# A change to a kernel

A Trainium2 kernel in raw Bass. Each change is traced through the code before it is run; then its result is given, and at the end why.

## The inputs

The reference program's inputs, by name, type and shape:

~~~text
L0_attn_x: float32 [2, 2048, 256]
L0_attn_Wq: float32 [256, 256]
L0_attn_bq: float32 [256]
L0_attn_Wk: float32 [256, 256]
L0_attn_bk: float32 [256]
L0_attn_Wv: float32 [256, 256]
L0_attn_bv: float32 [256]
L0_attn_Wo: float32 [256, 256]
L0_attn_bo: float32 [256]
L0_ffn_w1: float32 [8, 256, 128]
L0_ffn_b1: float32 [8, 128]
L0_ffn_w2: float32 [8, 128, 256]
L0_ffn_b2: float32 [8, 256]
L0_ffn_centroids: float32 [8, 256]
L0_ffn_w_route: float32 [8, 256]
L0_c: float32 [2, 256]
L0_wmod: float32 [256, 1536]
~~~

## The kernel

This version passes the check below. Parts that the changes do not touch are left out, as marked.

~~~python
import math
import concourse.bass as bass
from concourse import mybir
from contextlib import ExitStack
F32 = mybir.dt.float32
F32R = mybir.dt.float32r
ALU = mybir.AluOpType
ACT = mybir.ActivationFunctionType
AXX = mybir.AxisListType.X
P = 128
LN_EPS = 1e-5
DEN_EPS = 1e-6
NORM_EPS2 = 1e-24
GATE_MIN = 0.25
class Unit:
    def __init__(self, it, h, n_units, per_batch):
        self.it, self.h, self.n_units, self.per_batch = it, h, n_units, per_batch
    def plus(self, d):
        k = self.h + d
        return Unit(self.it + k // 2 if k // 2 else self.it, k % 2, self.n_units, self.per_batch)
    def __bool__(self):
        return not isinstance(self.it, int) or 0 <= 2 * self.it + self.h < self.n_units
    def nth(self, i):
        return isinstance(self.it, int) and 2 * self.it + self.h == i
    def count(self, n=1, c=0):
        return self.it * (2 * n) + (self.h * n + c)
    def tile(self, t):
        return self.it * 4 + (2 * self.h + t)
    def batch(self):
        return self.it // (self.per_batch // 2)
def wait(eng, sem, value):
    if isinstance(value, int) and value <= 0:
# ... lines 33 to 42 stand in the diff
    S, E = x.shape
    B = cT.shape[1]
    NE, _, HID = w1.shape
    NC = E // P
    NT = S // P
    NU = NT // 2
    UPB = NU // B
# ... lines 50 to 54 left out
    with ctx:
        def sb(name, shape, dt=F32):
            return ctx.enter_context(nc.sbuf_tensor(name, shape, dt))
        def skip(name, n_bytes):
            sb(name, [P, n_bytes // 4])
        def sem(name):
            return ctx.enter_context(nc.semaphore(name))
        def unit(u):
            return Unit(u // 2, u % 2, NU, UPB)
# ... lines 64 to 71 left out
        x_sb = sb("x_sb", [P, NT, E])
        q_sb = sb("q_sb", [P, NT, E])
        ident = sb("ident", [P, P])
        ones_r = sb("ones_r", [P, P], F32R)
        ones_f = ones_r[:, :].bitcast(F32)
# ... lines 77 to 86 left out
        early = sb("early", [P, NC * 6 * E])
        wmod_sb = early[:, :].rearrange("p (c n) -> p c n", c=NC)
        qz = early[:, 0:2 * E].rearrange("p (t e) -> p t e", t=2)
        wv_sb = early[:, 2 * E:4 * E].rearrange("p (c n) -> p c n", c=NC)
        kv_b = early[:, 4 * E:5 * E].rearrange("p (c n) -> p c n", c=NC)
# ... lines 92 to 99 stand in the diff
        mod_row = sb("mod_row", [P, B, 5, E])
        hid_pair = sb("hid_pair", [P, 2, NP * 4 * P], F32R)
# ... lines 102 to 130 stand in the diff
        w2_raw = w_raw[:, NE:2 * NE, :]
# ... lines 132 to 136 left out
        b2_r = sb("b2_r", [P, E], F32R)
# ... lines 138 to 142 left out
        SLOTS = 4
# ... lines 144 to 149 left out
        nat = sb("nat", [P, SLOTS, 2, E])
        nat_e = sb("nat_e", [P, 2, E])
        tr_f = sb("tr_f", [P, 2, NC, 2 * P])
        skip("ahead_of_tr", 192)
        tr_hi = sb("tr_hi", [P, 3, NC, 2 * P], F32R)
        tr_lo = sb("tr_lo", [P, 3, NC, 2 * P], F32R)
# ... lines 156 to 162 stand in the diff
        z = sb("z", [P, 2, NH])
# ... lines 164 to 173 left out
        gT_f = sb("gT_f", [4 * NE, 2, 2 * P])
        gT_r = sb("gT_r", [P, 2, 2 * P], F32R)
        bank = [ctx.enter_context(nc.psum_tensor(f"bank{i}", [P, 512], F32)) for i in range(8)]
# ... lines 177 to 182 stand in the diff
        scratch = bank[1][:, 2 * P + 8 * NE:]
        logit, second_of, g_sel = (
            scratch[:, 2 * i * NE:2 * (i + 1) * NE].rearrange("p (t e) -> p t e", t=2) for i in range(3))
        d_c = sem("d_c"); d_wmod = [sem(f"d_wmod{k}") for k in range(3)]; d_qk = [sem(f"d_qk{c}") for c in range(NC)]
# ... lines 187 to 199 left out
        w_hi_done = sem("w_hi_done"); w_hi_end = sem("w_hi_end"); w_ready = sem("w_ready")
# ... lines 201 to 211 stand in the diff
        e_st = sem("e_st"); e_stats = sem("e_stats"); e_eps = sem("e_eps"); e_pow = sem("e_pow")
# ... lines 213 to 223 left out
        def wait_alone(eng, met, on, value):
            wait(eng, on, value)
            if not isinstance(value, int):
                eng.sem_inc(met, 1)
# ... lines 228 to 233 left out
        def gated(p):
# ... lines 235 to 242 stand in the diff
            return any(u.nth(j) for j in range(2, 5))
        def weight_rows(i, part):
            if isinstance(i, int) and i >= NE:
                return w2_parts[part][:, i - NE:i - NE + 1, :]
            return w1_parts[part][:, bass.ds(i, 1), :]
        def slot_of(u):
            return u.count() % SLOTS
        def rstd_call(u):
# ... lines 251 to 261 stand in the diff
            return bank[1] if u.nth(0) else bank[0]
# ... lines 263 to 269 left out
        def _(sp):
# ... lines 271 to 276 left out
            def load_wmod(k):
                cols_k = slice(k * 2 * E, (k + 1) * 2 * E)
                sp.dma_start(wmod_sb[:, :, cols_k], wmod_chunks[:, :, cols_k]).then_inc(d_wmod[k], 16)
            load_x(0, 0)
            load_wmod(0)
            for c in range(NC):
# ... lines 283 to 288 stand in the diff
            load_x(1, 1)
            sp.dma_start(w1_raw[:, 0, :, :], w1[:, 0:P, :].rearrange("e p j -> p e j")).then_inc(d_w, 16)
# ... lines 291 to 299 stand in the diff
            sp.dma_start(mod_row[:, :, 4, :], mod_dram[:, 4, :].partition_broadcast(P)).then_inc(bo_got, 16)
            sp.wait_ge(modrow_step, 5)
            for g, k in enumerate(MOD_ROWS):
                sp.dma_start(mod_dram[:, k, :], mod_of[32 * g:32 * g + B, :]).then_inc(mod_put, 16)
# ... lines 304 to 309 stand in the diff
                             x_sb[:, bass.ds(u.tile(0), 2), :]).then_inc(y_out[u.h], 16)
            def put_gates(u):
                wait(sp, e_gT, u.count(1, 1))
                sp.dma_start(g_dram[u.h, :, :], gT_f[0:NE, u.h, :]).then_inc(g_put, 16)
# ... lines 314 to 336 left out
        def _(pool):
            gp = nc.gpsimd
# ... lines 339 to 348 left out
            pool.wait_ge(const_step, 4)
# ... lines 350 to 356 stand in the diff
                if not eps_made:
                    gp.tensor_scalar(neg_mean[:, of, :], mv[:, of, :, 0], -1.0, None, ALU.mult)
                    gp.tensor_scalar(var_eps[:, of, :], mv[:, of, :, 1], LN_EPS, None, ALU.add).then_inc(eps, 1)
                wait(pool, eps, made)
                gp.tensor_tensor(rstd[:, of, :], var_eps[:, of, :], halves, ALU.pow).then_inc(power, 1)
                wait(pool, power, made)
                gp.tensor_tensor(neg_mr[:, of, :], neg_mean[:, of, :], rstd[:, of, :], ALU.mult).then_inc(done, 1)
            def rstd_a(u, n=1):
                wait(pool, a_stats, u.count(1, n))
                wait(pool, a_xn, u.count(1, n - SLOTS))
# ... lines 367 to 390 stand in the diff
                gp.tensor_tensor(xt, xt, of_batch(mod_row[:, :, 4, :], u.batch()).to_broadcast([P, 2, E]), ALU.add)\
                  .then_inc(a_bo, 1)
            def step_a(u):
                if u.nth(UPB + 6):
# ... lines 395 to 406 stand in the diff
                    make_prod(unit(0))
# ... lines 408 to 513 left out
            for u in range(1, NU):
                step_a(unit(u))
                if u == UPB - 2:
# ... lines 517 to 536 stand in the diff
            ac.activation(bqk_r[0:1, :], bqk_raw[0:1, :], ACT.Copy).then_inc(bqk_ready, 1)
            def normalise(u):
# ... lines 539 to 561 stand in the diff
            def negative_part(u, t):
                wait(act, a_qk, u.count(2, t + 1))
                ac.activation(e_sb[:, t, :], bank[2 + t][:, :], ACT.Relu, scale=-1.0).then_inc(a_neg, 1)
            def exp_qk(u, t):
                wait(act, a_neg, u.count(2, t + 1))
                ac.activation(e_sb[:, t, :], e_sb[:, t, :], ACT.Exp, scale=-1.0).then_inc(a_exp, 1)
            def keep_ksum_kv():
                act.wait_ge(f_ksum, B)
# ... lines 570 to 583 stand in the diff
            def hi_o(u):
# ... lines 585 to 605 left out
            def square(u):
                wait(act, e_h, u.count(1, 1))
                wait(act, e_rn, u.count(1, -1))
                for t in range(2):
                    ac.activation(xn[:, t, :], nat_e[:, t, :], ACT.Square,
                                  accum_out=h_n2[:, u.h, t:t + 1]).then_inc(e_sq, 1)
# ... lines 612 to 624 stand in the diff
                    hi_e(unit(0))
# ... lines 626 to 629 left out
                if u.nth(UPB + 6):
# ... lines 631 to 636 stand in the diff
                    cast_weights(u.count(1, 1))
# ... lines 638 to 647 left out
            for c, (tp_done, hf, hi) in enumerate(((a_tp_first, a_hf_first, a_hi_first), (a_tp, a_hf, a_hi))):
                act.wait_ge(tp_done, 1)
                ac.activation(tr_f[:, 0, c, :], bank[5 + c][:, 0:2 * P], ACT.Identity,
                              bias=mod_col[:, c, 0:1], scale=mod_col[:, 2 + c, 0:1]).then_inc(hf, 1)
# ... lines 652 to 657 stand in the diff
                    ac.activation(b2_t, b2_raw, ACT.Copy).then_inc(b2_split, 1)
                    act.wait_ge(warm_done, 1)
                else:
                    rows = slice(32 * (part - 1), 32 * (part - 1) + NE)
# ... lines 662 to 678 left out
            def step_e(u):
# ... lines 680 to 683 left out
# ... lines 684 to 690 stand in the diff
# ... lines 691 to 726 left out
        def _(pe):
            te = nc.tensor
            def mm3(out_ap, l_hi, l_lo, r_hi, r_lo, start, stop, shared=False):
                te.matmul(out_ap, l_hi, r_hi, start=start, stop=False, skip_group_check=shared)
                te.matmul(out_ap, l_hi, r_lo, start=False, stop=False, skip_group_check=shared)
                return te.matmul(out_ap, l_lo, r_hi, start=False, stop=stop, skip_group_check=shared)
# ... lines 733 to 739 left out
            def tp_first():
                pe.wait_ge(a_xn, 1)
                for c, done in enumerate((a_tp_first, a_tp)):
                    for t in range(2):
                        last = te.transpose(bank[5 + c][:, t * P:(t + 1) * P], nat[:, 0, t, c * P:(c + 1) * P], ident[:, :])
# ... lines 745 to 756 stand in the diff
                    if u.nth(0) and t == 0:
                        pe.wait_ge(a_hi if c else a_hi_first, 1)
                        pe.wait_ge(qk_ready, c + 1)
                        for w in (wqk_hi, wqk_lo):
                            te.matmul(bank[2][:, :], tr_hi[:, 0, c, 0:P], w[:, c, :], start=(c == 0 and w is wqk_hi), stop=False)
# ... lines 762 to 769 stand in the diff
                te.matmul(bank[2 + t][:, :], ones_r[:, :], bqk_r[:, :], start=False, stop=True).then_inc(a_qk, 1)
# ... lines 771 to 776 stand in the diff
                                         k_sb[:, u.h, t, :], start=(first_of_batch and t == 0 and c == 0),
# ... lines 778 to 790 stand in the diff
                    attend(unit(1))
# ... lines 792 to 797 stand in the diff
# ... lines 798 to 808 left out
                if u.plus(-1):
# ... lines 810 to 817 stand in the diff
                for c in range(NC):
                    last = te.matmul(bank[0][:, k * B:(k + 1) * B], wmod_sb[:, c, k * P:(k + 1) * P],
                                     c_silu[:, c, :], start=(c == 0), stop=(c == NC - 1))
# ... lines 821 to 833 stand in the diff
# ... lines 834 to 837 left out
            def sum_centroids():
                pe.wait_ge(cent_sq_ready, 1)
                pe.wait_ge(modcol_ready, 1)
                for c in range(NC):
                    last = te.matmul(bank[0][:, 0:NE], ones_f, cent_sq[:, c, :], start=(c == 0), stop=(c == NC - 1))
# ... lines 843 to 853 stand in the diff
# ... lines 854 to 863 left out
            def attend(u):
# ... lines 865 to 870 left out
                for t in range(2):
                    tok = slice(t * P, (t + 1) * P)
                    to = bank[0][:, t * E:(t + 1) * E]
# ... lines 874 to 882 left out
            def route(u):
# ... lines 884 to 891 left out
            def first(u, p):
# ... lines 893 to 897 left out
                if u.nth(0) and p == 0:
# ... lines 899 to 905 stand in the diff
                    for c in range(NC):
                        last = mm3(to, w1_hi[:, c, e, :], w1_lo[:, c, e, :], tr_hi[:, h, c, :], tr_lo[:, h, c, :],
                                   c == 0, c == NC - 1)
                last.then_inc(e_f1, 1)
            def second(u, p):
# ... lines 911 to 918 left out
                for t in range(2):
                    tok = slice(t * P, (t + 1) * P)
                    to = sums(u, t)
# ... lines 922 to 999 left out
        def _(dve):
# ... lines 1001 to 1029 left out
            def split_a(u):
                h = u.h
# ... lines 1032 to 1037 stand in the diff
            dve.wait_ge(c_exp_ready, 1)
            ve.tensor_scalar(c_den[:, :, :], c_exp[:, :, :], 1.0, None, ALU.add).then_inc(silu_step, 1)
            ve.bn_stats(stats[:, 0, 1, :], x_sb[:, 1, :]).then_inc(a_st, 1)
# ... lines 1041 to 1055 left out
            stats_a(u0.plus(1))
# ... lines 1057 to 1062 stand in the diff
            dve.wait_ge(d_small, 16 * N_SMALL)
            TT(cent_sq[:, :, :], route_raw[:, :, 0:NE], route_raw[:, :, 0:NE], ALU.mult).then_inc(cent_sq_ready, 1)
# ... lines 1065 to 1083 left out
            def mod_rows_read():
                dve.wait_ge(modrow_done, 1)
                ve.tensor_scalar(gate_sign, gates, 0.0, 2.0, ALU.is_ge, ALU.mult).then_inc(modrow_step, 1)
                for g in (2, 3):
                    rows = slice(32 * g, 32 * g + B)
# ... lines 1089 to 1098 left out
            def bias_o():
                dve.wait_ge(modrow_step, 5)
                TT(ga_bo, bo_raw, mod_of[0:B, :], ALU.mult).then_inc(bo_ready, 1)
            def feature_map(u, t):
                h = u.h
# ... lines 1104 to 1150 stand in the diff
                by_chunk = product[:, :].rearrange(chunks, c=NC)
                TT(by_chunk, by_chunk, mod_row[:, b:b + 1, 0, :].to_broadcast([P, NC, E]), ALU.mult).then_inc(f_m_read, 1)
# ... lines 1153 to 1259 left out
            def step_e(u):
# ... lines 1261 to 1303 left out
                if u and not at_end(u):
# ... lines 1305 to 1314 stand in the diff
            def ahead_of_norm(u):
# ... lines 1316 to 1318 left out
            def step_a(u):
# ... lines 1320 to 1323 left out
                if any(u.nth(j) for j in range(UPB + 5, UPB + 8)):
# ... lines 1325 to 1336 stand in the diff
                    add_attention(unit(1))
# ... lines 1338 to 1348 stand in the diff
                if u.nth(UPB + 4):
# ... lines 1350 to 1356 left out
                    modulate_e(unit(0))
# ... lines 1358 to 1365 stand in the diff
                    mod_rows_clip()
# ... lines 1367 to 1381 left out
def kernel(**inputs):
# ... lines 1383 to 1386 left out
    B, S, E = a["attn_x"].shape
    route = np.concatenate([a["ffn_centroids"].T, a["ffn_w_route"].T], axis=1)
# ... lines 1389 to 1396 stand in the diff
        "b2": np.concatenate([a["ffn_b2"], a["ffn_b2"]]),
        "cT": a["c"].T,
# ... lines 1399 to 1410 left out
~~~

## The check

Each version is built for the chip and then run in the instruction-level simulator with its race detector on. The run must end, and the outputs must be finite and agree with the reference within bounds. A version can fail by a data race, a semaphore race, a deadlock, NaN or inf, wrong values, a read of memory that it has not written, or a refusal by the build. The simulator fills memory that was never written with NaN and refuses most reads of bytes that still belong to an earlier tile. The race detector takes semaphore waits and drains, with what follows from them, as order. Queue order serves between TensorE's matmuls and transposes, except in the row-tile case below; on another engine it does not order a compute instruction's write after an earlier compute instruction's read, whatever the distance. It also counts as data races, when nothing orders them, two engines on one PSUM bank and 32-partition quadrant, reads included; two matmuls from different row tiles of one tiling mode into one bank and quadrant; and two Pool instructions in which different Q7 cores both read or both write the same 16 partitions, the cores being counted from each operand's start partition. A wait on an engine's compute instruction covers its earlier compute instructions. Most reads of SBUF or PSUM bytes last written under another tensor's name are refused, padding included.

## Change 1, to the kernel above

~~~diff
--- before.py
+++ after.py
@@ -33,10 +33,10 @@
         return
     eng.wait_ge(sem, value)
 HALVES = (0, 64)
-WARM = (24, 6)
+WARM = 24
 N_SMALL = 3
 MOD_ROWS = (0, 3, 1, 2)
-IN_HALVES = 8
+PLAIN = 3
 SINGLE_POWERS = 8
 BO_STEPS = (6, 8, 8, 10, 14, 15)
 def adaln_block(nc, x, wqkvT, rows, cols, woT, w1, w2, b2, cT, wmod, out):
@@ -92,8 +92,9 @@
         kv_m = early[:, 5 * E:6 * E].rearrange("p (c n) -> p c n", c=NC)
         n_prod = 2 * NH * (D + 1)
         prod = early[:, 6 * E:6 * E + n_prod].rearrange("p (k d) -> p k d", d=D + 1)
-        xk_sb = early[:, 6 * E + n_prod:6 * E + n_prod + NC * NC * (P + B)].rearrange(
-            "p (c k n) -> p c k n", c=NC, k=NC)
+        xk_sb = early[:, 6 * E + n_prod:6 * E + n_prod + NC * E].rearrange("p (c n) -> p c n", c=NC)
+        last_scaled_row = early[:, 0:2 * E]
+        wv_first = early[:, 4 * E:6 * E].rearrange("p (c n) -> p c n", c=NC)
         Z_AHEAD = 5
         z_ahead = early[:, 11 * E - Z_AHEAD * 2 * NH:11 * E].rearrange("p (u t h) -> p u t h", u=Z_AHEAD, t=2)
         mod_col = sb("mod_col", [P, 4, B])
@@ -102,29 +103,30 @@
         hid_hi, hid_lo = (hid_pair[:, i, :].rearrange("p (s j n) -> p s j n", s=NP, j=2) for i in range(2))
         setup_r = hid_pair[:, :, :].rearrange("p i n -> p (i n)")
         n_qk = NC * 2 * E
-        wqk_hi, wqk_lo = (setup_r[:, i * n_qk:(i + 1) * n_qk].rearrange("p (c n) -> p c n", c=NC) for i in range(2))
-        wqk_raw = q_sb[:, 0:NC * 2, :].rearrange("p (c k) e -> p c (k e)", c=NC)
+        wqk_parts = [setup_r[:, i * n_qk:(i + 1) * n_qk].rearrange("p (c n) -> p c n", c=NC) for i in range(4)]
+        wqk_hi, wqk_lo = wqk_parts[0:2]
+        fold_parts = [wqk_parts[2:4], wqk_parts[0:2]]
+        wqk_raw = q_sb[:, 12:12 + NC * 2, :].rearrange("p (c k) e -> p c (k e)", c=NC)
         m_hi = sb("m_hi", [P, B, NC, E], F32R)
         m_lo = sb("m_lo", [P, B, NC, E], F32R)
         skip("ahead_of_qz", 64)
         qz_hi = sb("qz_hi", [P, NC, E], F32R)
         qz_lo = sb("qz_lo", [P, NC, E], F32R)
         hid_g = sb("hid_g", [P, 2, 2, 2 * P])
-        k_sum = hid_g
+        last_row = hid_g[:, :, :, :].rearrange("p s j n -> p (s j n)")[:, 0:3 * E]
         g_bc = sb("g_bc", [P, NP, 2, 2 * P])
         setup_f = g_bc[:, :, :, :].rearrange("p s j n -> p (s j n)")
         bqk_raw, bo_raw = setup_f[0:33, 0:2 * E], setup_f[0:B, 2 * E:3 * E]
         b2_raw = setup_f[0:NE, 3 * E:4 * E]
         mod_of = setup_f[:, 4 * E:5 * E]
-        bqk_t = setup_r[0:33, 2 * n_qk:2 * n_qk + 2 * E]
-        b2_t = setup_r[0:NE, 2 * n_qk + 2 * E:2 * n_qk + 3 * E]
+        b2_t = setup_f[0:NE, 5 * E:6 * E].bitcast(F32R)
+        bqk_t = setup_f[0:33, 6 * E:8 * E].bitcast(F32R)
         gate_sign, gate_abs, gate_size = (q_sb[0:64, 8 + k, :] for k in range(3))
         skip("ahead_of_bqk", 128)
         bqk_r = sb("bqk_r", [P, 2 * E], F32R)
         cols_sb = sb("cols_sb", [P, NC * 2 * NE + NC + NE])
         route_raw = cols_sb[:, 0:NC * 2 * NE].rearrange("p (c n) -> p c n", c=NC)
-        bv_sb = cols_sb[:, NC * 2 * NE:NC * 2 * NE + NC]
-        b1_sb = cols_sb[:, NC * 2 * NE + NC:]
+        b1_sb = cols_sb[:, NC * 2 * NE:NC * 2 * NE + NE]
         wo_sb = sb("wo_sb", [P, NC, E])
         w_raw = q_sb[:, NT - 2 * NE:NT, :]
         w1_raw = w_raw[:, 0:NE, :].rearrange("p (c g) (k j) -> p c (g k) j", c=NC, k=E // HID)
@@ -156,7 +158,7 @@
         e_sb = sb("e_sb", [P, 2, 2 * E])
         k_sb = sb("k_sb", [P, 2, 2, E])
         y_g = k_sb[:, 1, :, :]
-        bv_all = sb("bv_all", [P, NC, B])
+        last_scale = sb("last_scale", [P, NC * B])
         ksum_row = sb("ksum_row", [P, B, E])
         ga_bo = ksum_row[0:B, 0, :]
         den = sb("den", [P, 2, NH])
@@ -177,6 +179,9 @@
         chunks = "p (c n) -> p c n"
         mod_dram = nc.dram_tensor("mod_dram", (B, 5, E), F32, kind="Internal").ap()
         g_dram = nc.dram_tensor("g_dram", (2, NE, 2 * P), F32, kind="Internal").ap()
+        folded = [q_sb[:, 4:4 + NC * 2, :].rearrange("p (c k) e -> p c (k e)", c=NC), tr_f.rearrange("p h c n -> p h (c n)")]
+        c_sum = nat_e[0:B, :, :].rearrange("p t e -> p (t e)")
+        cv_sum, bv_raw = gT_f[0:B, 0, :], gT_f[0:B, 1, :]
         xn = bank[7][:, :].rearrange("p (t e) -> p t e", t=2)
         lgT = bank[1][0:4 * NE, 0:2 * P]
         lg = bank[1][:, 2 * P:2 * P + 8 * NE].rearrange("p (t k) -> p t k", t=2)
@@ -201,11 +206,16 @@
         a_bo = sem("a_bo")
         bqk_step = sem("bqk_step"); qk_hi_end = sem("qk_hi_end"); bqk_ready = sem("bqk_ready")
         a_st = sem("a_st"); a_eps = sem("a_eps"); a_stats = sem("a_stats"); a_pow = sem("a_pow"); a_rstd = sem("a_rstd")
+        a_one = sem("a_one"); t_lo = sem("t_lo"); d_last = sem("d_last"); d_bv = sem("d_bv")
+        c_made = sem("c_made"); c_kept = sem("c_kept"); scale_made = sem("scale_made")
+        scale_kept = sem("scale_kept"); row_scaled = sem("row_scaled"); folded_made = sem("folded_made")
+        fold_hi = sem("fold_hi"); fold_lo = sem("fold_lo"); d_fold = [sem(f"d_fold{b}") for b in range(B)]
+        cv_made = sem("cv_made"); cv_kept = sem("cv_kept"); v_row = sem("v_row"); v_folded = sem("v_folded"); d_vfold = sem("d_vfold")
         a_tp_first = sem("a_tp_first"); a_hf_first = sem("a_hf_first"); a_hi_first = sem("a_hi_first")
-        a_xn = sem("a_xn"); a_tp = sem("a_tp"); a_hf = sem("a_hf"); a_hi = sem("a_hi"); a_hi_end = sem("a_hi_end"); a_lo = sem("a_lo")
+        a_xn = sem("a_xn"); a_tp = sem("a_tp"); a_hf = sem("a_hf"); a_hi = sem("a_hi"); a_lo = sem("a_lo")
         a_qk = sem("a_qk"); a_exp = sem("a_exp"); a_neg = sem("a_neg")
-        a_fm = sem("a_fm"); a_kst = sem("a_kst"); a_kv = sem("a_kv"); f_acc = sem("f_acc"); f_shift = sem("f_shift"); f_kvt = sem("f_kvt"); f_bv = sem("f_bv")
-        f_ksum = sem("f_ksum"); f_ksrow = sem("f_ksrow"); f_step = sem("f_step"); f_kvm = sem("f_kvm")
+        a_fm = sem("a_fm"); a_kv = sem("a_kv"); f_acc = sem("f_acc"); f_kvt = sem("f_kvt")
+        f_ksum = sem("f_ksum"); f_ksrow = sem("f_ksrow"); f_kvm = sem("f_kvm")
         f_m = sem("f_m"); f_m_hi = sem("f_m_hi"); f_m_read = sem("f_m_read"); f_ready = sem("f_ready")
         o_prod = sem("o_prod"); o_den = sem("o_den"); o_z = sem("o_z"); o_qz = sem("o_qz"); o_tp = sem("o_tp")
         o_hi = sem("o_hi"); o_lo = sem("o_lo"); o_y = sem("o_y"); o_x1 = sem("o_x1")
@@ -235,8 +245,10 @@
             return bank[2 + p][:, :] if p == NP - 1 else hid_g[:, p % 2, :, :].rearrange("p j n -> p (j n)")
         def sums(u, t):
             return bank[7 * t][:, 0:E] if u.nth(NU - 1) else bank[6][:, t * E:(t + 1) * E]
-        def cast_late(u):
-            return any(u.nth(j) for j in range(UPB + 1, NU))
+        def plain(u):
+            return any(u.nth(j) for j in range(PLAIN))
+        def weights_of(u):
+            return wqk_parts[0:2] if plain(u) else fold_parts[u.batch()]
         def weights_late(u):
             return any(u.nth(j) for j in range(UPB + 1, UPB + 4))
         def weights_ahead(u):
@@ -251,11 +263,13 @@
             return u if u < SINGLE_POWERS else SINGLE_POWERS + (u - SINGLE_POWERS) // 2
         def lo_calls(u, t=1):
             k = u.count()
-            return 2 * k + t + 1 if k < IN_HALVES else IN_HALVES + k + 1
+            return (a_lo, 2 * k + t + 1) if k < PLAIN else (t_lo, k + 1 - PLAIN)
         def xk_bank(b):
             return bank[6 if b else 4][:, :]
         def kvt(b, c):
-            return bank[6][:, E + c * P:E + (c + 1) * P] if b else bank[1][:, c * (P + B):(c + 1) * (P + B)]
+            return bank[6][:, E + c * P:E + (c + 1) * P] if b else bank[1][:, c * P:(c + 1) * P]
+        def last_feature(n):
+            return ident[:, P - 1:P].to_broadcast([P, n])
         def z_of(u):
             return next((z_ahead[:, j, :, :] for j in range(Z_AHEAD) if u.nth(j)), z[:, :, :])
         def norm_bank(u):
@@ -283,6 +297,7 @@
                 sp.dma_start(wqk_raw[:, c, :], wqkvT[c * P:(c + 1) * P, 0:2 * E]).then_inc(d_qk[c], 16)
                 if c == 0:
                     load_x(0, 1)
+            sp.dma_start(last_row, wqkvT[E - 1, :].partition_broadcast(P)).then_inc(d_last, 16)
             load_wmod(1)
             load_wmod(2)
             load_x(1, 0)
@@ -291,9 +306,15 @@
             sp.dma_start(w1_raw[:, 1, :, :], w1[:, P:2 * P, :].rearrange("e p j -> p e j")).then_inc(d_w, 16)
             sp.dma_start(w2_raw, w2.rearrange("e p d -> p e d")).then_inc(d_w, 16)
             sp.dma_start(wo_sb[:, :, :], woT.rearrange("(c p) n -> p c n", p=P)).then_inc(d_wo, 16)
+            def put_rows(b):
+                sp.wait_ge(c_kept, 1)
+                sp.wait_ge(folded_made, NC * (b + 1))
+                sp.dma_start(folded[b][P - 1:P, 1, :], c_sum[b:b + 1, :]).then_inc(d_fold[b], 16)
             for it in range(2, NU // 2):
                 load_x(it, 0)
                 load_x(it, 1)
+                if it == 2:
+                    put_rows(0)
             sp.wait_ge(bo_ready, 1)
             sp.dma_start(mod_dram[:, 4, :], ga_bo).then_inc(bo_put, 16)
             sp.wait_ge(bo_put, 16)
@@ -304,6 +325,11 @@
             sp.wait_ge(mod_put, 16 * len(MOD_ROWS))
             sp.dma_start(mod_row[:, :, 0:4, :], mod_dram[:, 0:4, :].partition_broadcast(P)).then_inc(mod_got, 16)
             sp.dma_start(wv_sb, wqkvT[:, 2 * E:3 * E].rearrange("(c p) n -> p c n", p=P)).then_inc(d_wv, 16)
+            put_rows(1)
+            sp.wait_ge(cv_kept, 1)
+            sp.wait_ge(v_folded, B)
+            for b, to in enumerate((wv_first, wv_sb)):
+                sp.dma_start(to[P - 1:P, 1, :], cv_sum[b:b + 1, :]).then_inc(d_vfold, 16)
             def store(u):
                 wait(sp, e_y, u.count(1, 1))
                 sp.dma_start(out_tiles[:, bass.ds(u.tile(0), 2), :],
@@ -350,7 +376,10 @@
             gp.affine_select(out=heads, in_=heads, compare_op=ALU.is_ge, fill=0.0,
                              base=D - 1, pattern=[[D, P // D], [0, D]], channel_multiplier=-1)\
               .then_inc(const_ready, 1)
-            gp.memset(k_sum[:, :, :, :], 0.0).then_inc(a_kst, 1)
+            gp.memset(nat[:, PLAIN, :, E - 1:E], 1.0).then_inc(a_one, 1)
+            def one_for_last(u):
+                wait(pool, a_tp, u.count(1, 1))
+                gp.memset(nat[:, slot_of(u), :, E - 1:E], 1.0).then_inc(a_one, 1)
             def make_rstd(made, i, n, eps, power, done, eps_made=False):
                 of = slice(i, i + n)
                 halves = minus_half[:, 0:2 * n].rearrange("p (i t) -> p i t", t=2)
@@ -367,24 +396,23 @@
                 make_rstd(rstd_call(u.count()) + 1, slot_of(u), n, a_eps, a_pow, a_rstd)
             def split_lo(u):
                 h = u.h
-                if cast_late(u):
-                    wait(pool, a_hi_end, u.count(1, 1) - (UPB + 1))
-                else:
-                    wait(pool, a_hi, u.count(1, 1))
+                wait(pool, a_hi, u.count(1, 1))
                 wait(pool, a_qk, u.count(2, -2))
-                for t in range(2) if u.count() < IN_HALVES else (None,):
-                    tok = slice(None) if t is None else slice(t * P, (t + 1) * P)
+                for t in range(2):
+                    tok = slice(t * P, (t + 1) * P)
                     gp.tensor_tensor(tr_lo[:, h, :, tok], tr_f[:, h, :, tok], tr_hi[:, h, :, tok].bitcast(F32),
                                      ALU.subtract).then_inc(a_lo, 1)
+            def low_folded(b, c):
+                pool.wait_ge(fold_hi, NC * b + c + 1)
+                gp.tensor_tensor(fold_parts[b][1][:, c, :], folded[b][:, c, :], fold_parts[b][0][:, c, :].bitcast(F32),
+                                 ALU.subtract).then_inc(fold_lo, 1)
             def split_weights_lo(i):
-                pool.wait_ge(w_hi_end, i + 1)
+                if i < 3 or UPB + 1 <= i <= UPB + 3:
+                    pool.wait_ge(w_hi_end, i + 1 if i < 3 else 3 + i - UPB)
+                else:
+                    pool.wait_ge(w_hi_done, i + 1 - 3 - 3 * (i > UPB + 3))
                 gp.tensor_tensor(weight_rows(i, 1), w_raw[:, i:i + 1, :], weight_rows(i, 0).bitcast(F32), ALU.subtract)\
                   .then_inc(w_ready, 1)
-            def add_ksum(u):
-                b = u.batch()
-                wait(pool, a_fm, u.count(2, 2))
-                wait_alone(pool, met_g, a_kst, u.count(1, 1))
-                gp.tensor_tensor(k_sum[:, b, :, :], k_sum[:, b, :, :], k_sb[:, u.h, :, :], ALU.add).then_inc(a_kst, 1)
             def add_bo(u):
                 wait_alone(pool, met_g, a_xn, u.count(1, 1))
                 xt = x_sb[:, bass.ds(u.tile(0), 2), :]
@@ -395,12 +423,20 @@
                     rstd_e(unit(0))
                 if any(u.nth(j) for j in range(SINGLE_POWERS - 2)):
                     rstd_a(u.plus(2))
-                if u.plus(1):
+                if plain(u):
+                    one_for_last(u)
+                if plain(u.plus(1)):
                     split_lo(u.plus(1))
-                if u.plus(-1):
-                    add_ksum(u.plus(-1))
+                if u.nth(1):
+                    for c in range(NC):
+                        low_folded(0, c)
+                if u.nth(5):
+                    for c in range(NC):
+                        low_folded(1, c)
                 if weights_ahead(u):
                     split_weights_lo(u.count(1, -2))
+                if u.plus(-3):
+                    split_weights_lo(u.count())
                 if u.nth(UPB + 2):
                     pool.wait_ge(f_ksrow, 1)
                     gp.memset(prod[:, :, D:D + 1], DEN_EPS)
@@ -517,20 +553,20 @@
                     normalise_centroids()
             norm_e(u0)
             make_qz(unit(2))
-            add_ksum(unit(NU - 1))
             pipeline(gp, step_e, -1, 6, NU - 6)
         @block.scalar
         def _(act):
             ac = nc.scalar
             act.dma_start(c_sb[:, :, :], cT.rearrange("(c p) b -> p c b", p=P)).then_inc(d_c, 16)
-            act.dma_start(bqk_raw[0:1, :], rows[:, 0:2 * E]).then_inc(d_bias, 16)
+            act.dma_start(bqk_raw[0:B, :], rows[0, 0:2 * E].partition_broadcast(B)).then_inc(d_bias, 16)
             act.dma_start(bqk_raw[32:33, :], rows[:, 0:2 * E]).then_inc(d_bias, 16)
             act.wait_ge(d_c, 16)
             ac.activation(c_exp[:, :, :], c_sb[:, :, :], ACT.Exp, scale=-1.0).then_inc(c_exp_ready, 1)
-            small = [(bo_raw, rows[0, 2 * E:3 * E].partition_broadcast(B)), (cols_sb[:, :], cols), (b2_raw, b2[0:NE, :])]
+            small = [(bo_raw, rows[0, 2 * E:3 * E].partition_broadcast(B)), (cols_sb[:, 0:NC * 2 * NE + NE], cols), (b2_raw, b2[0:NE, :])]
             assert len(small) == N_SMALL
             for to, of in small:
                 act.dma_start(to, of).then_inc(d_small, 16)
+            act.dma_start(bv_raw, rows[0, 3 * E:4 * E].partition_broadcast(B)).then_inc(d_bv, 16)
             act.wait_ge(zero_rows, 1)
             act.wait_ge(d_bias, 32)
             ac.activation(bqk_t[32:33, :], bqk_raw[32:33, :], ACT.Copy).then_inc(bqk_step, 1)
@@ -539,23 +575,42 @@
                 i = slot_of(u)
                 wait(act, a_rstd, rstd_call(u.count()) + 1)
                 wait(act, a_kv, u.count(1, 1 - SLOTS))
+                n = E if plain(u) else E - 1
                 for t in range(2):
-                    last = ac.activation(nat[:, i, t, :], x_sb[:, u.tile(t), :], ACT.Identity,
+                    last = ac.activation(nat[:, i, t, 0:n], x_sb[:, u.tile(t), 0:n], ACT.Identity,
                                          bias=neg_mr[:, i, t:t + 1], scale=rstd[:, i, t:t + 1])
                 last.then_inc(a_xn, 1)
             def modulate(u, b):
                 wait(act, a_tp, u.count(1, 1))
                 if u.plus(-2):
-                    wait(act, a_lo, lo_calls(u.plus(-2)))
+                    wait(act, *lo_calls(u.plus(-2)))
                 tp = bank[5][:, :].rearrange(chunks, c=NC)
                 for c in range(NC):
                     last = ac.activation(tr_f[:, u.h, c, :], tp[:, c, :], ACT.Identity,
                                          bias=of_batch(mod_col[:, c, :], b), scale=of_batch(mod_col[:, 2 + c, :], b))
                 last.then_inc(a_hf, 1)
-            def cast_activations(u):
-                wait(act, a_hf, u.count(1, 1))
+            def cast_transposed(u):
+                wait(act, a_tp, u.count(1, 1))
                 wait(act, a_qk, u.count(2, -2))
-                ac.activation(tr_hi[:, u.h, :, :], tr_f[:, u.h, :, :], ACT.Copy).then_inc(a_hi_end, 1)
+                ac.activation(tr_hi[:, u.h, :, :].rearrange("p c n -> p (c n)"), bank[5][:, :], ACT.Copy).then_inc(a_hi, 1)
+            def scale_last_row(b):
+                act.wait_ge(d_last, 16)
+                act.wait_ge(scale_kept, 1)
+                wait(act, folded_made, NC * b)
+                ac.activation(last_scaled_row, last_row[:, 0:2 * E], ACT.Identity,
+                              scale=last_scale[:, b:b + 1]).then_inc(row_scaled, 1)
+            def scale_last_value_row():
+                act.wait_ge(folded_made, NC * B)
+                for b in range(B):
+                    last = ac.activation(last_scaled_row[:, b * E:(b + 1) * E], last_row[:, 2 * E:3 * E], ACT.Identity,
+                                         scale=last_scale[:, b:b + 1])
+                last.then_inc(v_row, 1)
+            def cast_folded(b, c):
+                act.wait_ge(folded_made, NC * b + c + 1)
+                if c == NC - 1:
+                    act.wait_ge(d_fold[b], 16)
+                wait(act, a_qk, 2 * PLAIN * b)
+                ac.activation(fold_parts[b][0][:, c, :], folded[b][:, c, :], ACT.Copy).then_inc(fold_hi, 1)
             def cast_weights(i):
                 act.wait_ge(d_w, 48)
                 ac.activation(weight_rows(i, 0), w_raw[:, i:i + 1, :], ACT.Copy).then_inc(w_hi_end, 1)
@@ -570,14 +625,11 @@
                 act.wait_ge(f_kvt, NC * B)
                 ac.activation(ksum_row[:, 1, :], bank[6][:, 0:E], ACT.Copy)
                 ac.activation(kv_b[:, :, :].rearrange("p c n -> p (c n)"), bank[6][:, E:2 * E], ACT.Copy).then_inc(f_ksrow, 1)
-            def scale_xk(b):
+            def keep_xk(b):
                 act.wait_ge(a_kv, UPB * (b + 1))
-                wait(act, f_kvm, b)
-                for c in range(NC):
-                    last = ac.activation(xk_sb[:, c, :, 0:P],
-                                         xk_bank(b)[:, c * E:(c + 1) * E].rearrange("p (k n) -> p k n", k=NC), ACT.Identity,
-                                         scale=mod_col[:, 2 + c, b:b + 1])
-                last.then_inc(f_acc, 1)
+                wait(act, f_ksum, b)
+                wait(act, f_kvt, NC * b)
+                ac.activation(xk_sb[:, :, :].rearrange("p c n -> p (c n)"), xk_bank(b), ACT.Copy).then_inc(f_acc, 1)
             def hi_m(b, product):
                 act.wait_ge(f_m_read, b + 1)
                 ac.activation(m_hi[:, b, :, :].rearrange("p c n -> p (c n)"), product[:, :], ACT.Copy).then_inc(f_m_hi, 1)
@@ -612,13 +664,13 @@
             def step_a(u):
                 if u.nth(UPB + 4):
                     hi_m(0, bank[1])
+                if u.nth(UPB + 1):
+                    keep_xk(0)
                 negative_part(u, 0)
-                if u.nth(UPB + 1):
-                    scale_xk(0)
-                if u.plus(1):
+                if plain(u.plus(1)):
                     modulate(u.plus(1), u.plus(1).batch())
-                if u.plus(1) and cast_late(u.plus(1)):
-                    cast_activations(u.plus(1))
+                elif u.plus(1):
+                    cast_transposed(u.plus(1))
                 exp_qk(u, 0)
                 if u.nth(NU - 1):
                     square(unit(0))
@@ -631,6 +683,16 @@
                     hi_o(unit(1))
                 if u.plus(2):
                     normalise(u.plus(2))
+                if u.nth(1):
+                    for c in range(NC):
+                        cast_folded(0, c)
+                if u.nth(3):
+                    scale_last_row(1)
+                if u.nth(5):
+                    for c in range(NC):
+                        cast_folded(1, c)
+                if u.nth(6):
+                    scale_last_value_row()
                 if u.nth(UPB + 4):
                     hi_o(unit(0))
                 if u.plus(1) and weights_late(u.plus(1)):
@@ -652,6 +714,7 @@
                 act.wait_ge(hf, 1)
                 ac.activation(tr_hi[:, 0, c, :], tr_f[:, 0, c, :], ACT.Copy).then_inc(hi, 1)
             normalise(u0.plus(1))
+            scale_last_row(0)
             def split_b2_hi(part):
                 if part == 0:
                     act.wait_ge(d_small, 16 * N_SMALL)
@@ -684,7 +747,7 @@
                 if u.nth(0):
                     keep_ksum_kv()
                 if u.nth(-1):
-                    scale_xk(1)
+                    keep_xk(1)
                 if u.plus(3):
                     hi_o(u.plus(3))
                 if u:
@@ -745,12 +808,20 @@
                     last.then_inc(done, 1)
             def tp_a(u):
                 wait(pe, a_xn, u.count(1, 1))
-                wait(pe, a_hf, u.count(1, 0))
+                if plain(u.plus(-1)):
+                    wait(pe, a_hf, u.count(1, 0))
+                else:
+                    wait(pe, *lo_calls(u.plus(-1)))
+                if u.nth(PLAIN):
+                    pe.wait_ge(a_one, 1)
                 transposes(nat[:, slot_of(u), :, :], bank[5]).then_inc(a_tp, 1)
             def qk(u, t):
                 h = u.h
                 if not u.nth(0) or t:
-                    wait(pe, a_lo, lo_calls(u, t))
+                    wait(pe, *lo_calls(u, t))
+                if t == 0 and (u.nth(PLAIN) or u.nth(UPB)):
+                    pe.wait_ge(fold_lo, NC * (u.batch() + 1))
+                w_hi, w_lo = weights_of(u)
                 tok = slice(t * P, (t + 1) * P)
                 wait(pe, a_fm, u.count(2, t - 1))
                 for c in range(NC):
@@ -762,8 +833,12 @@
                         pe.wait_ge(a_lo, c + 1)
                         te.matmul(bank[2][:, :], tr_lo[:, 0, c, 0:P], wqk_hi[:, c, :], start=False, stop=False)
                         continue
-                    mm3(bank[2 + t][:, :], tr_hi[:, h, c, tok], tr_lo[:, h, c, tok],
-                        wqk_hi[:, c, :], wqk_lo[:, c, :], c == 0, False)
+                    last = mm3(bank[2 + t][:, :], tr_hi[:, h, c, tok], tr_lo[:, h, c, tok],
+                        w_hi[:, c, :], w_lo[:, c, :], c == 0, not plain(u) and c == NC - 1)
+                    if not plain(u) and c == NC - 1:
+                        last.then_inc(a_qk, 1)
+                if not plain(u):
+                    return
                 if u.nth(0) and t == 0:
                     pe.wait_ge(ones_ready, 1)
                     pe.wait_ge(bqk_ready, 2)
@@ -771,6 +846,8 @@
             def xk(u):
                 b, first_of_batch, last_of_batch = u.batch(), u.nth(0) or u.nth(UPB), u.nth(UPB - 1) or u.nth(NU - 1)
                 wait(pe, a_fm, u.count(2, 2))
+                if plain(u):
+                    wait(pe, a_one, u.count(1, 2))
                 for t in range(2):
                     for c in range(NC):
                         last = te.matmul(xk_bank(b)[:, c * E:(c + 1) * E], nat[:, slot_of(u), t, c * P:(c + 1) * P],
@@ -778,13 +855,19 @@
                                          stop=(last_of_batch and t == 1), skip_group_check=True)
                 last.then_inc(a_kv, 1)
             def kv_of(b, c):
-                pe.wait_ge(d_wv, 16)
+                pe.wait_ge(d_vfold, 16 * B)
                 pe.wait_ge(f_acc, b + 1)
-                pe.wait_ge(f_shift, 1)
+                values = wv_sb if b else wv_first
                 for k in range(NC):
-                    last = te.matmul(kvt(b, c), wv_sb[:, k, c * P:(c + 1) * P], xk_sb[:, k, c, 0:P if b else P + B],
+                    last = te.matmul(kvt(b, c), values[:, k, c * P:(c + 1) * P], xk_sb[:, k, c * P:(c + 1) * P],
                                      start=(k == 0), stop=(k == NC - 1))
                 last.then_inc(f_kvt, 1)
+            def value_constants():
+                pe.wait_ge(d_wv, 16)
+                pe.wait_ge(c_kept, 1)
+                for c in range(NC):
+                    last = te.matmul(bank[1][0:B, 0:E], mod_col[:, c, :], wv_sb[:, c, :], start=(c == 0), stop=(c == NC - 1))
+                last.then_inc(cv_made, 1)
             def step_a(u):
                 qk(u, 0)
                 if u.nth(NU - 1):
@@ -792,6 +875,8 @@
                     tp_e(unit(0))
                 if u.plus(1):
                     tp_a(u.plus(1))
+                if u.nth(6):
+                    value_constants()
                 if u.nth(UPB + 1):
                     sum_k(0, bank[0][:, 0:E])
                 if u.nth(UPB + 2):
@@ -810,8 +895,9 @@
                     xk(u.plus(-1))
             u0 = unit(0)
             pe.wait_ge(zero_first, 1)
-            for _ in range(WARM[0]):
-                te.matmul(bank[3][:, 0:E], b2_r[:, 0:P], b2_r[:, :], start=True, stop=True)
+            for _ in range(WARM):
+                last = te.matmul(bank[3][:, 0:E], b2_r[:, 0:P], b2_r[:, :], start=True, stop=True)
+            last.then_inc(warm_done, 1)
             pe.wait_ge(d_wmod[0], 16)
             pe.wait_ge(silu_ready, 1)
             for k in range(4):
@@ -821,13 +907,17 @@
             last.then_inc(modcol_done, 1)
             pe.wait_ge(const_ready, 1)
             tp_first()
-            for _ in range(WARM[1]):
-                last = te.matmul(bank[3][:, 0:E], b2_r[:, 0:P], b2_r[:, :], start=True, stop=True)
-            last.then_inc(warm_done, 1)
+            pe.wait_ge(modcol_ready, 1)
+            te.matmul(bank[7][:, 0:B], last_feature(P), mod_col[:, 3, :], start=True, stop=True).then_inc(scale_made, 1)
+            for c in range(NC):
+                pe.wait_ge(d_qk[c], 16)
+                last = te.matmul(bank[1][0:B, :], mod_col[:, c, :], wqk_raw[:, c, :], start=(c == 0), stop=(c == NC - 1))
+            last.then_inc(c_made, 1)
             def mod_rows():
                 pe.wait_ge(d_wmod[1], 16)
                 pe.wait_ge(d_wmod[2], 16)
                 pe.wait_ge(wide_ready, 1)
+                pe.wait_ge(scale_kept, 1)
                 for c in range(NC):
                     for g, k in enumerate(MOD_ROWS):
                         last = te.matmul(bank[7][32 * g:32 * (g + 1), 0:E], c_wide[:, c, :],
@@ -843,11 +933,9 @@
                 last.then_inc(cent_done, 1)
             step_a(unit(1))
             def sum_k(b, to):
-                pe.wait_ge(a_kst, UPB * (b + 1) + 1)
+                pe.wait_ge(f_acc, b + 1)
                 pe.wait_ge(cent_n2_ready, 1)
-                for t in range(2):
-                    last = te.matmul(to, ones_f, k_sum[:, b, t, :], start=(t == 0), stop=(t == 1))
-                last.then_inc(f_ksum, 1)
+                te.matmul(to, last_feature(P), xk_sb[:, 1, :], start=True, stop=True).then_inc(f_ksum, 1)
             def make_m(b, to):
                 pe.wait_ge(d_wo, 16)
                 pe.wait_ge(f_kvm, b + 1)
@@ -899,7 +987,7 @@
                     pe.wait_ge(w_ready, NU)
                     pe.wait_ge(a_fm, 2 * NU - 1)
                 if u.nth(0) and p == NP - 1:
-                    pe.wait_ge(a_hf, NU)
+                    pe.wait_ge(t_lo, NU - PLAIN)
                 for j in range(2):
                     e = 2 * p + j
                     to = bank[2 + p][:, 2 * P * j:2 * P * (j + 1)]
@@ -1032,6 +1120,30 @@
                 wait(dve, a_hf, u.count(1, 1))
                 wait(dve, a_qk, u.count(2, -2))
                 ve.tensor_copy(tr_hi[:, h, :, :], tr_f[:, h, :, :]).then_inc(a_hi, 1)
+            def low_transposed(u):
+                wait(dve, a_hi, u.count(1, 1))
+                wait(dve, a_qk, u.count(2, -2))
+                TT(tr_lo[:, u.h, :, :].rearrange("p c n -> p (c n)"), bank[5][:, :],
+                   tr_hi[:, u.h, :, :].rearrange("p c n -> p (c n)").bitcast(F32), ALU.subtract).then_inc(t_lo, 1)
+            def fold(b, c):
+                dve.wait_ge(row_scaled, b + 1)
+                if b:
+                    dve.wait_ge(a_lo, 2 * PLAIN)
+                ve.scalar_tensor_tensor(folded[b][:, c, :], wqk_raw[:, c, :], mod_col[:, 2 + c, b:b + 1], last_scaled_row,
+                                        ALU.mult, ALU.subtract).then_inc(folded_made, 1)
+            def keep_c():
+                dve.wait_ge(c_made, 1)
+                TT(c_sum, bank[1][0:B, :], bqk_raw[0:B, :], ALU.add).then_inc(c_kept, 1)
+            def keep_value_constants():
+                dve.wait_ge(cv_made, 1)
+                dve.wait_ge(d_bv, 16)
+                TT(cv_sum, bank[1][0:B, 0:E], bv_raw, ALU.add).then_inc(cv_kept, 1)
+            def fold_values(b):
+                dve.wait_ge(v_row, 1)
+                for c in range(NC):
+                    last = ve.scalar_tensor_tensor((wv_sb if b else wv_first)[:, c, :], wv_sb[:, c, :], mod_col[:, 2 + c, b:b + 1],
+                                                   last_scaled_row[:, b * E:(b + 1) * E], ALU.mult, ALU.subtract)
+                last.then_inc(v_folded, 1)
             u0 = unit(0)
             dve.wait_ge(x_in[0], 16)
             ve.bn_stats(stats[:, 0, 0, :], x_sb[:, 0, :])
@@ -1057,6 +1169,8 @@
             eps_a(u0.plus(1))
             dve.wait_ge(qk_hi_end, 1)
             low_weights(1)
+            dve.wait_ge(scale_made, 1)
+            ve.tensor_copy(last_scale[:, 0:B], bank[7][:, 0:B]).then_inc(scale_kept, 1)
             for c, hi in enumerate((a_hi_first, a_hi)):
                 dve.wait_ge(hi, 1)
                 TT(tr_lo[:, 0, c, :], tr_f[:, 0, c, :], tr_hi[:, 0, c, :].bitcast(F32), ALU.subtract).then_inc(a_lo, 1)
@@ -1104,47 +1218,30 @@
                 wait(dve, a_exp, u.count(2, t + 1))
                 if t == 0:
                     wait(dve, a_kv, u.count(1, -1))
-                    wait(dve, a_kst, u.count(1, 0))
+                    if u.nth(2):
+                        dve.wait_ge(fold_lo, NC)
+                    if u.nth(6):
+                        dve.wait_ge(folded_made, NC * B)
                 ve.scalar_tensor_tensor(q_sb[:, u.tile(t), :], bank[2 + t][:, 0:E], 1.0, e_sb[:, t, 0:E],
                                         ALU.add, ALU.max)
                 ve.scalar_tensor_tensor(k_sb[:, h, t, :], bank[2 + t][:, E:2 * E], 1.0, e_sb[:, t, E:2 * E],
                                         ALU.add, ALU.max).then_inc(a_fm, 1)
-            def keep_shifts():
-                dve.wait_ge(modcol_ready, 1)
-                for c in range(NC):
-                    last = ve.tensor_copy(xk_sb[:, c, :, P:], mod_col[:, c:c + 1, :].to_broadcast([P, NC, B]))
-                last.then_inc(f_shift, 1)
             def split_weights(u):
                 i = u.count()
                 dve.wait_ge(d_w, 48)
-                src = w_raw[:, i:i + 1, :]
-                hi = weight_rows(i, 0)
-                if weights_late(u):
-                    wait(dve, w_hi_end, 3 + u.count(1, 1) - (UPB + 1))
-                else:
-                    ve.tensor_copy(hi, src).then_inc(w_hi_done, 1)
-                    wait(dve, w_hi_done, i + 1 - 3 - 3 * (i > UPB + 3))
-                TT(weight_rows(i, 1), src, hi.bitcast(F32), ALU.subtract).then_inc(w_ready, 1)
+                if not weights_late(u):
+                    ve.tensor_copy(weight_rows(i, 0), w_raw[:, i:i + 1, :]).then_inc(w_hi_done, 1)
             def keep_ksum(b, sums):
                 dve.wait_ge(f_ksum, b + 1)
                 ve.tensor_copy(ksum_row[:, b, :], sums).then_inc(f_ksrow, 1)
-            def mask_kv(b, c):
-                dve.wait_ge(f_ksrow, b + 1)
-                dve.wait_ge(f_kvt, NC * b + c + 1)
-                made = kv_b[:, c, :] if b else kvt(b, c)[:, 0:P]
-                ve.scalar_tensor_tensor(kv_b[:, c, :], ksum_row[:, b, c * P:(c + 1) * P], bv_all[:, c, b:b + 1],
-                                        made, ALU.mult, ALU.add).then_inc(f_step, 1)
-            def shift_bias():
-                dve.wait_ge(f_kvt, NC)
-                for c in range(NC):
-                    last = TT(bv_all[:, c, :], kvt(0, c)[:, P:], bv_sb[:, c:c + 1].to_broadcast([P, B]), ALU.add)
-                last.then_inc(f_bv, 1)
-                dve.wait_ge(f_bv, 1)
             def place_kv(b):
-                dve.wait_ge(f_step, NC * (b + 1))
-                wait(dve, f_m, b)
+                dve.wait_ge(f_kvt, NC * (b + 1))
+                if b:
+                    dve.wait_ge(f_ksrow, B)
+                    dve.wait_ge(f_m, b)
                 mask = head_mask[:, :].rearrange("p (o n) -> p o n", o=1).to_broadcast([P, NC, P])
-                TT(kv_m, kv_b, mask, ALU.mult).then_inc(f_kvm, 1)
+                made = kv_b if b else bank[1][:, 0:E].rearrange(chunks, c=NC)
+                TT(kv_m, made, mask, ALU.mult).then_inc(f_kvm, 1)
             def scale_m(b, product):
                 dve.wait_ge(f_m, b + 1)
                 dve.wait_ge(mod_got, 16)
@@ -1305,10 +1402,7 @@
                     lo_hid(u, NP - 1)
                 if u.plus(5) and not u.nth(-1):
                     denominators(u.plus(5))
-                if u.nth(2):
-                    mask_kv(1, 0)
                 if u.nth(3):
-                    mask_kv(1, 1)
                     place_kv(1)
                 if u.nth(4):
                     scale_m(1, bank[7])
@@ -1325,12 +1419,12 @@
                     denominators(u.plus(-3 - UPB))
                 if u.plus(-3):
                     split_weights(u)
-                if u.nth(UPB):
-                    dve.wait_ge(w_ready, UPB + 1)
-                if u.nth(NU - 1):
-                    dve.wait_ge(w_ready, NU)
-                if u.plus(1) and not cast_late(u.plus(1)):
+                if plain(u.plus(1)):
                     split_a(u.plus(1))
+                elif u.plus(1):
+                    low_transposed(u.plus(1))
+                if u.count() >= UPB:
+                    dve.wait_ge(w_ready, 2 * (u.count() - UPB) + 2)
                 feature_map(u, 0)
                 if u.nth(NU - 1):
                     lo_e(unit(0))
@@ -1338,11 +1432,7 @@
                 feature_map(u, 1)
                 if u.nth(UPB + 1):
                     keep_ksum(0, bank[0][:, 0:E])
-                    keep_shifts()
                 if u.nth(UPB + 2):
-                    shift_bias()
-                    mask_kv(0, 0)
-                    mask_kv(0, 1)
                     place_kv(0)
                 if u.nth(UPB + 3):
                     scale_m(0, bank[1])
@@ -1358,8 +1448,20 @@
                 for k in ahead_of_norm(u.count()):
                     stats_a(unit(k))
             stats_a(unit(2))
+            keep_c()
             for u in range(NU):
                 step_a(unit(u))
+                if u == 0:
+                    for c in range(NC):
+                        fold(0, c)
+                if u == 4:
+                    for c in range(NC):
+                        fold(1, c)
+                if u == 6:
+                    keep_value_constants()
+                if u == 7:
+                    for b in range(B):
+                        fold_values(b)
                 if u == 1:
                     mod_rows_read()
                 if u == 2:
@@ -1389,8 +1491,8 @@
     given = {
         "x": a["attn_x"].reshape(B * S, E),
         "wqkvT": np.concatenate([a["attn_Wq"].T, a["attn_Wk"].T, a["attn_Wv"].T], axis=1),
-        "rows": np.concatenate([a["attn_bq"], a["attn_bk"], a["attn_bo"]]).reshape(1, 3 * E),
-        "cols": np.concatenate([route[:P], route[P:], a["attn_bv"].reshape(2, P).T, a["ffn_b1"].T], axis=1),
+        "rows": np.concatenate([a["attn_bq"], a["attn_bk"], a["attn_bo"], a["attn_bv"]]).reshape(1, 4 * E),
+        "cols": np.concatenate([route[:P], route[P:], a["ffn_b1"].T], axis=1),
         "woT": a["attn_Wo"].T,
         "w1": a["ffn_w1"],
         "w2": a["ffn_w2"],
~~~

### Trace

1. Hunks in the diff's order.
 - Constants: `WARM = 24`, `PLAIN = 3`; `IN_HALVES` goes.
 - `early` views: `xk_sb` is unscaled, [P, NC, E]; `last_scaled_row` is 0:2E; `wv_first` is 4E:6E.
 - `hid_pair` is cut into four `wqk_parts`; `wqk_raw` moves to `q_sb` tiles 12..15; `last_row` replaces `k_sum` in `hid_g`; `bqk_t` and `b2_t` move to `setup_f`.
 - `last_scale`, `folded` (`q_sb` tiles 4..7, and `tr_f`), `c_sum` in `nat_e`, `cv_sum`/`bv_raw` in `gT_f`; new semaphores.
 - Helpers: `plain`, `weights_of`, `lo_calls` (pair), `kvt`, `last_feature`.
 - SP: loads of `last_row`, `put_rows`, two `d_vfold` DMAs.
 - Pool: ones into `nat` column E-1, `low_folded`, all low halves of the weights; `add_ksum` goes.
 - ACT: `cast_transposed`, `scale_last_row`, `scale_last_value_row`, `cast_folded`, `keep_xk`.
 - PE: `tp_a`, `qk`, `xk`, `kv_of`, `value_constants`, `sum_k`, constant matmuls into banks 7 and 1.
 - DVE: `low_transposed`, `fold`, `keep_c`, `keep_value_constants`, `fold_values`; weight lows, `mask_kv` and `shift_bias` go.
 - Host: `rows` is 4E wide, `cols` loses bv.

2. Sizes. The printed indices fit E = 256, P = 128, NC = 2, NE = 8, NP = 4, NU = 16, UPB = 8, B = 2. `setup_r` has 2·4·512 = 4096 columns, and four parts of n_qk = 1024 fill it. `setup_f` has 2048 = 8E columns, so 6E:8E is its end. `last_row` needs 3E of 4E. `w_raw` is tiles 16..31, clear of 12..15. All close.

3. Algebra. A normalised row sums to about zero, so the last feature equals minus the others. `fold` forms scale·W minus the scaled last row; row P-1 of chunk 1 becomes zero and is then replaced by `c_sum`. `last_feature(P)` times `mod_col[:, 3, :]` broadcasts partition 127's chunk-1 scale. The ones in `nat` column E-1 make row 127 of `xk_sb[:, 1, :]` the key sum that `sum_k` reads. The result is sound.

4. Ones in `nat`. `a_one` is 1 from the first memset (slot 3), then 2, 3, 4 for units 0..2. `xk(u)` waits `u.count(1, 2)` = 2, 3, 4 for those. Unit 4 reuses slot 0: `normalise` writes only 0:E-1, and PE passed `xk(0)` in step 1, before `tp_a(4)` in step 3. `one_for_last` waits `a_tp`, so the transpose has read the real column. Closed.

5. Bank 5 and `tr_hi`. `tp_a(1..3)` wait `a_hf` 1..3; `tp_a(4)` waits `t_lo` 1. ACT's read is ordered before DVE's by `wait(dve, a_hi, u.count(1, 1))`. Can ACT's `a_hi` 4 overtake DVE's 3? `cast_transposed(3)` needs `tp_a(3)`, behind `qk(2, 0)`, which needs `a_lo` 5 from Pool, which waited `a_hi` 3. It cannot.

6. `fold`, first and second batch. For b = 0 it writes `q_sb` tiles 4..7 at the end of DVE step 0. `put_rows(0)` waits `folded_made` 2 and `c_kept`; ACT waits `d_fold[0]` for c = 1; Pool follows on `fold_hi`; `feature_map(2, 0)` waits `fold_lo` 2 before overwriting tile 4. For b = 1, `a_lo` 6 releases `tr_f` (two increments for each of three units), and `scale_last_row(1)` waits `folded_made` 2 before overwriting `last_scaled_row`. `feature_map(6, 0)` waits `folded_made` 4 before writing over `wqk_raw`, which DVE itself read. That wait covers a DVE write after a DVE read. Closed.

7. Weight parts. `cast_folded(1, c)` waits `a_qk` 6, so units 0..2 have finished with `wqk_parts[0:2]`; `qk(3)` waits `fold_lo` 2 and `qk(8)` waits 4. Closed.

8. Expert weights. Pool's order is i = 0, 1, 3, 2, 4, 5, and on to 15. DVE step 8 needs `w_ready` 2 (0 and 1), step 9 needs 4 (0..3), step 15 needs 16. `w_hi_done` is 1 for i = 3, 6 for i = 8, 7 for i = 12; `w_hi_end` is 4 for i = 9. The counts agree.

9. Banks 7 and 1. `mod_rows` waits `scale_kept` before bank 7 is reused, and `value_constants` waits `c_kept` before bank 1. The DVE line that orders `bqk_raw` before `keep_c` is left out, as are the calls of `bias_o` and `sum_k(1, ...)`; no verdict is drawn there.

10. Value weights, the in-place part. After DVE step 7 the loop runs `for b in range(B): fold_values(b)`. The body is:
 `dve.wait_ge(v_row, 1)`
 `ve.scalar_tensor_tensor((wv_sb if b else wv_first)[:, c, :], wv_sb[:, c, :], ...)`
 `last.then_inc(v_folded, 1)`.
 By hand, four instructions are issued: b0c0 reads `wv_sb[:, 0, :]` and writes `wv_first`; b0c1 reads `wv_sb[:, 1, :]`; b1c0 writes `wv_sb[:, 0, :]` in place; b1c1 writes `wv_sb[:, 1, :]` in place.
 Does anything order the write of b1c0 after the read of b0c0? Both are on DVE. The only wait between them is `v_row` ≥ 1. ACT increments that once, in `scale_last_value_row`, before b0c0 even starts, so the second wait says nothing about b0. `v_folded` is waited for only by SP (`sp.wait_ge(v_folded, B)`). No drain is printed between them. The check states that queue order outside TensorE does not order a write after an earlier read, whatever the distance. The Trainium skill's page on VectorE describes a per-op DRAIN as a start-to-start gap, and it warns only about reads after writes; the write-after-read rule here is the check's. The pair b0c0/b1c0 is therefore unordered, and so is b0c1/b1c1.

11. Could another relation cover it? PE's earlier read of `wv_sb` is covered by `cv_made` at u = 6. The d_vfold DMAs come after `v_folded` 2, hence after all four instructions. Neither separates b0 from b1. The suspicion stands on every schedule, since the instructions always run in this form.

12. The rest. `kv_of` waits `d_vfold` 32, the full count of both DMAs. `place_kv(0)` waits `f_kvt` 2 before writing `kv_m` over half of `wv_first`. `keep_xk(1)` waits `f_ksum` 1 and `f_kvt` 2 before reusing `xk_sb`. No cycle appears: SP's `put_rows(1)` needs only DVE step 4, and `value_constants` needs only `d_wv` and `c_kept`.

13. Weighing. The printed build operands look legal, the values are right and the counts close. The certain fault is the in-place `fold_values(1)` overwriting `wv_sb` with no wait on `fold_values(0)`'s reads. The forecast is a data race between two DVE instructions on `wv_sb`, reported around step 7.

Verdict before the run: it fails with a data race (chance of passing: 12 in 100).

### Result

The version passed the check.

## Why change 1 passed

A near version failed with a semaphore race:

~~~text
SemaphoreRace: DVE (I-4406) increments semaphore 182:a_lo from 6 to 7 and is not ordered after PE (I-2142)'s wait for it >= 6, which can be met by Pool (I-317) (incremented it to 6) and also by this update: on hardware the wait may pass after either.
~~~

From that version to this one:

~~~diff
--- before.py
+++ after.py
@@ -207,5 +207,5 @@
         bqk_step = sem("bqk_step"); qk_hi_end = sem("qk_hi_end"); bqk_ready = sem("bqk_ready")
         a_st = sem("a_st"); a_eps = sem("a_eps"); a_stats = sem("a_stats"); a_pow = sem("a_pow"); a_rstd = sem("a_rstd")
-        a_one = sem("a_one"); d_last = sem("d_last"); d_bv = sem("d_bv")
+        a_one = sem("a_one"); t_lo = sem("t_lo"); d_last = sem("d_last"); d_bv = sem("d_bv")
         c_made = sem("c_made"); c_kept = sem("c_kept"); scale_made = sem("scale_made")
         scale_kept = sem("scale_kept"); row_scaled = sem("row_scaled"); folded_made = sem("folded_made")
@@ -264,5 +264,5 @@
         def lo_calls(u, t=1):
             k = u.count()
-            return 2 * k + t + 1 if k < PLAIN else PLAIN + k + 1
+            return (a_lo, 2 * k + t + 1) if k < PLAIN else (t_lo, k + 1 - PLAIN)
         def xk_bank(b):
             return bank[6 if b else 4][:, :]
@@ -584,5 +584,5 @@
                 wait(act, a_tp, u.count(1, 1))
                 if u.plus(-2):
-                    wait(act, a_lo, lo_calls(u.plus(-2)))
+                    wait(act, *lo_calls(u.plus(-2)))
                 tp = bank[5][:, :].rearrange(chunks, c=NC)
                 for c in range(NC):
@@ -812,5 +812,5 @@
                     wait(pe, a_hf, u.count(1, 0))
                 else:
-                    wait(pe, a_lo, lo_calls(u.plus(-1)))
+                    wait(pe, *lo_calls(u.plus(-1)))
                 if u.nth(PLAIN):
                     pe.wait_ge(a_one, 1)
@@ -819,5 +819,5 @@
                 h = u.h
                 if not u.nth(0) or t:
-                    wait(pe, a_lo, lo_calls(u, t))
+                    wait(pe, *lo_calls(u, t))
                 if t == 0 and (u.nth(PLAIN) or u.nth(UPB)):
                     pe.wait_ge(fold_lo, NC * (u.batch() + 1))
@@ -988,5 +988,5 @@
                     pe.wait_ge(a_fm, 2 * NU - 1)
                 if u.nth(0) and p == NP - 1:
-                    pe.wait_ge(a_lo, PLAIN + NU)
+                    pe.wait_ge(t_lo, NU - PLAIN)
                 for j in range(2):
                     e = 2 * p + j
@@ -1125,5 +1125,5 @@
                 wait(dve, a_qk, u.count(2, -2))
                 TT(tr_lo[:, u.h, :, :].rearrange("p c n -> p (c n)"), bank[5][:, :],
-                   tr_hi[:, u.h, :, :].rearrange("p c n -> p (c n)").bitcast(F32), ALU.subtract).then_inc(a_lo, 1)
+                   tr_hi[:, u.h, :, :].rearrange("p c n -> p (c n)").bitcast(F32), ALU.subtract).then_inc(t_lo, 1)
             def fold(b, c):
                 dve.wait_ge(row_scaled, b + 1)
~~~

The riskiest place is the handover of `tr_lo` from Pool to DVE. `split_lo` increments `a_lo` for units 1 and 2, and `low_transposed` serves units 3 to 15. `return (a_lo, 2 * k + t + 1) if k < PLAIN else (t_lo, k + 1 - PLAIN)` gives DVE's units 3 to 15 their own counter, 1 to 13, which matches `NU - PLAIN`; DVE still raises `a_lo` to 1 and 2 for unit 0.

In the near version DVE raised `a_lo` to 7 for unit 3. PE's wait for 6 is likely `qk(2, 1)`. It is issued after `tp_a(3)`, and `tp_a(3)` is enough, through `a_tp` and `cast_transposed(3)`, to release DVE. The message says both Pool's increment to 6 (its fourth, since DVE made the first two) and DVE's can meet that wait. PE could then read the second half of unit 2's `tr_lo` before Pool has written it. The rule, one wait not to be met by either of two engines' unordered increments, comes from the message; the check only names the semaphore race.

The forecast's pair also passed: `fold_values(0)` reads `wv_sb` and `fold_values(1)` overwrites it. The only printed wait between them, on `v_row`, does not order them. Likely the overwriting instruction's own read of the same chunk replaces the earlier DVE read in the detector's record (not run). The pass shows only that this pair is not reported.

On a chip. No chip run of this version is shown, and a pass in the simulator leaves that open.

The trace in hindsight. Step 13 went wrong when it called the pair of step 10 "the certain fault". Step 10 quoted `ve.scalar_tensor_tensor((wv_sb if b else wv_first)[:, c, :], wv_sb[:, c, :], ...)` and found no wait that orders the pair, which the printed lines bear out; step 11 let the suspicion stand "on every schedule". The run refutes the certainty. What was not weighed is that b1c0 reads exactly the bytes it writes, on the same engine as b0c0's read. The stated rule on writes after reads supported the suspicion, but the code does not show how the detector treats an in-place operand, so the forecast should have stayed open.

The real hazard was only half visited. Step 5 tested `a_hi` across two engines and step 6 counted `a_lo` to 6, but neither asked who else could increment `a_lo` at unit 3. The answer was printed in `lo_calls` and in `.then_inc(t_lo, 1)`. The other counts rechecked, `fold_lo`, `w_ready` and `a_one`, hold.

To carry over. When a change hands the making of a buffer from one engine to another midway, check that each wait on its counter cannot be met by the new engine's increment while the old engine's is outstanding; a separate semaphore closes this.
